# A change to a kernel

A Trainium2 kernel in raw Bass. Each change is traced through the code before it is run; then its result is given, and at the end why.

## The inputs

From the reference program:

~~~python
kernel_name = 'mk_conv_preact_d4_conv_nhwc192_1e7ddb'
~~~

The reference program's inputs, by name, type and shape:

~~~text
x: float32 [4, 64, 64, 192]
L0_conv_in_proj_weight: float32 [768, 192]
L0_conv_out_proj_weight: float32 [192, 384]
L0_conv_x_proj_weight: float32 [4, 44, 384]
L0_conv_dt_projs_weight: float32 [4, 384, 12]
L0_conv_dt_projs_bias: float32 [4, 384]
L0_conv_A_logs: float32 [1536, 16]
L0_conv_Ds: float32 [1536]
L0_conv_out_norm_weight: float32 [384]
L0_conv_out_norm_bias: float32 [384]
L1_conv_in_proj_w: float32 [768, 192]
L1_conv_conv_w: float32 [384, 1, 3, 3]
L1_conv_conv_b: float32 [384]
L1_conv_x_proj_w: float32 [4, 44, 384]
L1_conv_dt_w: float32 [4, 384, 12]
L1_conv_dt_bias: float32 [4, 384]
L1_conv_A_logs: float32 [1536, 16]
L1_conv_Ds: float32 [1536]
L1_conv_ln_w: float32 [384]
L1_conv_ln_b: float32 [384]
L1_conv_out_proj_w: float32 [192, 384]
L2_conv_in_proj_w: float32 [768, 192]
L2_conv_conv_w: float32 [384, 1, 3, 3]
L2_conv_conv_b: float32 [384]
L2_conv_x_proj_weight: float32 [4, 128, 384]
L2_conv_dt_projs_weight: float32 [4, 384, 96]
L2_conv_dt_projs_bias: float32 [4, 384]
L2_conv_A_logs: float32 [1536, 16]
L2_conv_Ds: float32 [1536]
L2_conv_ln_gamma: float32 [384]
L2_conv_ln_beta: float32 [384]
L2_conv_out_proj_w: float32 [192, 384]
L3_conv_in_proj_w: float32 [768, 192]
L3_conv_conv_w: float32 [3, 3, 1, 384]
L3_conv_conv_b: float32 [384]
L3_conv_x_proj_weight: float32 [4, 44, 384]
L3_conv_dt_projs_weight: float32 [4, 384, 12]
L3_conv_dt_projs_bias: float32 [4, 384]
L3_conv_A_logs: float32 [1536, 16]
L3_conv_Ds: float32 [1536]
L3_conv_ln_gamma: float32 [384]
L3_conv_ln_beta: float32 [384]
L3_conv_out_proj_w: float32 [192, 384]
~~~

## The kernel

This version passes the check below. Parts that the changes do not touch are left out, as marked.

~~~python
import numpy as np
import concourse.bass as bass
from concourse import mybir
from contextlib import ExitStack
F32 = mybir.dt.float32
ALU = mybir.AluOpType
ACT = mybir.ActivationFunctionType
AX = mybir.AxisListType
P = 128
IMAGES, H, W = 4, 64, 64
L = H * W
DM, DI, NS, K = 192, 384, 16, 4
GROUPS = 32
CB = 96
NCB = DM // CB
NDB = DI // P
# ... lines 17 to 27 stand in the diff
GN_EPS = 1e-5
LN_EPS = (1e-6, 1e-6, 1e-5, 1e-5)
# ... lines 30 to 52 stand in the diff
        a_neg = sb("a_neg", [P, K, NDB, NS])
        dsum = sb("dsum", [P, NDB])
        gn_mean = sb("gn_mean", [CB, NCB])
        gn_chan = sb("gn_chan", [CB, NCB, 2])
        gn_dev = sb("gn_dev", [CB, NCB])
        gn_sum = sb("gn_sum", [CB, NCB])
        gn_rstd = sb("gn_rstd", [CB, NCB])
        gn_bias = sb("gn_bias", [CB, NCB])
# ... lines 61 to 85 stand in the diff
        out_w = regB[:, o:o + NDB * DM].rearrange("p (d c) -> p d c", d=NDB); o += NDB * DM
        tap_w = regB[:, o:o + PE_TAPS * NDB * P].rearrange("p (k d j) -> p k d j", k=PE_TAPS, d=NDB)
        xn = spare[0:CB, 0:2 * NCB * T].rearrange("p (q c t) -> p q c t", q=2, c=NCB)
# ... lines 89 to 95 left out
        ps = ctx.enter_context(nc.psum_tensor("ps", [P, 8, T], F32))
        xd_dram = [nc.dram_tensor(f"xd_{l}", (K, NCH, RANK[l] + 2 * NS, T), F32).ap() for l in range(3)]
        x_dram = nc.dram_tensor("x_keep", (CB, NCB, L), F32).ap()
        sems = [ctx.enter_context(nc.semaphore(f"s{i}")) for i in range(32)]
        all_sems = range(sems[0].num, sems[-1].num + 1)
        assert [s.num for s in sems] == list(all_sems)
# ... lines 102 to 107 left out
        def in_order(view, k, d, n):
            at = n if k < 2 else n * -1 + (NCH - 1)
            v = view[:, d, :]
            if k % 2 == 0:
                return v[:, bass.ds(at * T, T)]
            return v.rearrange("p (h w) -> p w h", w=W)[:, bass.ds(at * RW, RW), :]
        def as_chunk(tile, k):
            return tile if k % 2 == 0 else tile.rearrange("p (w h) -> p w h", h=H)
        with nc.Block(no_gpsimd_drain=True) as block:
            loaded, = sems[:1]
# ... lines 118 to 130 stand in the diff
             bias_made, tap_made, border, xn_made, in_mm, pad_made, cv_mm, cv_step,
             cv_used, act_own, dve_own, a_made) = sems[:24]
            weights = 32 if last else 64
# ... lines 134 to 137 left out
            with nc.Block(no_gpsimd_drain=True) as block:
                @block.sync
                def _(sp):
                    if l == 0:
                        for h, loaded in enumerate((x_half0, x_half1)):
                            at = slice(h * L // 2, (h + 1) * L // 2)
                            sp.dma_start(xT[:, :, at], image_of(x_in, b)[:, :, at]).then_inc(loaded, 16)
                    sp.dma_start(in_w, w_in[l]).then_inc(in_loaded, 16)
                    sp.dma_start(vec[:], vecs[l]).then_inc(w_ready, 16)
                    sp.dma_start(out_w, w_out[l]).then_inc(w_ready, 16)
# ... lines 148 to 154 stand in the diff
                    if l == 0:
                        sp.wait_ge(x_half0, 16)
                        sp.wait_ge(x_half1, 16)
                    sp.wait_ge(in_loaded, 16)
                    sp.wait_ge(w_ready, weights)
                @block.gpsimd
                def _(pool):
# ... lines 162 to 168 left out
                def _(dve):
# ... lines 170 to 172 left out
                    if l == 0:
                        for h, loaded in enumerate((x_half0, x_half1)):
                            dve.wait_ge(loaded, 16)
                            with dve.Fori(0, NCH // 2) as j:
                                chunk_stats(j + h * (NCH // 2), stats_made)
                        dve.wait_ge(stats_made, NCH * NCB)
# ... lines 179 to 183 left out
                    nc.vector.tensor_scalar(gn_mean[:], ps[0:CB, 6, 0:NCB], -1.0, None,
                                            ALU.mult).then_inc(mean_made, 1)
# ... lines 186 to 290 left out
                def _(pe):
# ... lines 292 to 300 left out
                    with pe.Fori(0, NCH // 2) as j:
                        for q in range(2):
                            c = j * 2 + q
                            pe.wait_ge(xn_made, c * NCB + NCB)
# ... lines 305 to 327 left out
                                        start=tap == 0, stop=tap == PE_TAPS - 1)
                                last_mm.then_inc(cv_mm, 1)
            nc.all_engine_barrier(sems_to_clear=all_sems)
# ... lines 331 to 384 stand in the diff
                            sp.wait_ge(xd_mm, k * NCH + NCH)
# ... lines 386 to 404 stand in the diff
                    def project_x(k, n, bank):
                        if k > 1:
                            pe.wait_ge(xw_loaded, (k - 1) * 16)
                        for d in range(NDB):
                            mm = nc.tensor.matmul(as_chunk(ps[0:M, bank, :], k),
                                                  xp_w[:, k % 2, d, 0:M], in_order(u, k, d, n),
# ... lines 411 to 507 stand in the diff
                    for d in range(NDB):
                        nc.scalar.activation(skip_w[:, d, :], ident[:], ACT.Copy,
                                             scale=dsum[:, d:d + 1])
                    with act.Fori(0, NCH // 2) as j:
                        for q in range(2):
                            n = j * 2 + q
                            act.wait_ge(xd_mm, n + 1)
# ... lines 515 to 632 stand in the diff
            last = l == 3
            (in_loaded, x_half0, x_half1, out_loaded, ys_half, ys_made, ss_half, ss_made,
             stats_made, x_out, xn_made, in_mm, z_made, y_made, mean_mm, yc_made, sq_made, var_mm,
             ln_made, rs_made, yn_made, aff_made, gate_made, out_mm, res_made) = sems[:25]
            XN_FREE, Z_FREE, YC_FREE, RES_FREE = 2, 2, 2, 2
            PAIRS = NCH // 2
            with nc.Block(no_gpsimd_drain=True) as block:
                @block.sync
                def _(sp):
                    if not last:
                        kept = image_of(x_in, b) if l == 0 else x_dram
                        sp.dma_start(in_w, w_in[l]).then_inc(in_loaded, 16)
                        for h, loaded in enumerate((x_half0, x_half1)):
                            at = slice(h * L // 2, (h + 1) * L // 2)
                            sp.dma_start(xT[:, :, at], kept[:, :, at]).then_inc(loaded, 16)
                        sp.dma_start(out_w, w_out[l]).then_inc(out_loaded, 16)
                        for loaded in (in_loaded, x_half0, x_half1, out_loaded):
                            sp.wait_ge(loaded, 16)
# ... lines 651 to 655 left out
                def _(pe):
# ... lines 657 to 659 left out
                    with pe.Fori(0, NCH // 2) as j:
                        for q in range(2):
                            c = j * 2 + q
                            pe.wait_ge(xn_made, c * NCB + NCB)
                            pe.wait_ge(z_made, c + 1)
                            for d in range(NDB):
                                for cb in range(NCB):
                                    mm = nc.tensor.matmul(
# ... lines 668 to 840 left out
                def _(pool):
# ... lines 842 to 855 left out
                    def gate(p):
                        for c in (2 * p, 2 * p + 1):
                            pool.wait_ge(aff_made, c * NDB + NDB)
                            nc.gpsimd.tensor_tensor(yc[:, c % 4], yc[:, c % 4],
                                                    u[:, :, bass.ds(c * T, T)],
                                                    ALU.mult).then_inc(gate_made, 1)
# ... lines 862 to 875 left out
def _blocks(a, blocks, axis):
    s = a.shape
    a = a.reshape(s[:axis] + (blocks, s[axis] // blocks) + s[axis + 1:])
    return np.ascontiguousarray(np.moveaxis(a, axis + 1, 0))
def kernel(**inputs):
# ... lines 881 to 883 left out
    names = (
        dict(i="in_proj_weight", o="out_proj_weight", x="x_proj_weight", t="dt_projs_weight",
             tb="dt_projs_bias", w="out_norm_weight", b="out_norm_bias"),
        dict(i="in_proj_w", o="out_proj_w", x="x_proj_w", t="dt_w", tb="dt_bias", w="ln_w", b="ln_b"),
        dict(i="in_proj_w", o="out_proj_w", x="x_proj_weight", t="dt_projs_weight",
             tb="dt_projs_bias", w="ln_gamma", b="ln_beta"),
        dict(i="in_proj_w", o="out_proj_w", x="x_proj_weight", t="dt_projs_weight",
             tb="dt_projs_bias", w="ln_gamma", b="ln_beta"),
    )
    arrays = {
# ... lines 894 to 899 stand in the diff
    }
    zeros = np.zeros
    for l, n in enumerate(names):
        def of(key):
            return a[f"L{l}_conv_{key}"]
        arrays[f"w_in{l}"] = _blocks(of(n["i"]).T, NCB, 0)
        arrays[f"w_out{l}"] = _blocks(of(n["o"]).T, NDB, 0)
# ... lines 907 to 913 stand in the diff
        if l == 0:
            taps, cb = zeros((P, NDB, TAPS), np.float32), zeros((P, NDB), np.float32)
# ... lines 916 to 922 stand in the diff
    nc = bacc.Bacc("TRN2", target_bir_lowering=False, num_devices=1,
                   dynamic_dma_scratch_size=1024)
# ... lines 925 to 931 stand in the diff
    r = run_bass_kernel_spmd(nc, [{name + "_in": v for name, v in arrays.items()}], core_ids=[0])
    got = np.asarray(r.results[0]["x_out"])
    return np.ascontiguousarray(got.transpose(0, 3, 2, 1)).reshape(IMAGES, H, W, DM)
~~~

## The check

Each version is built for the chip and then run in the instruction-level simulator with its race detector on. The run must end, and the outputs must be finite and agree with the reference within bounds. A version can fail by a data race, a semaphore race, a deadlock, NaN or inf, wrong values, a read of memory that it has not written, or a refusal by the build. The simulator fills memory that was never written with NaN and refuses most reads of bytes that still belong to an earlier tile.

## Change 1, to the kernel above

~~~diff
--- before.py
+++ after.py
@@ -17,11 +17,15 @@
 T = 512
 NCH = L // T
 RW = T // W
-SG = 4
-NG = NS // SG
-ITEMS = NG * NDB
+PAIRS = NS // 2
 RING = 4
-TP = T + 2
+ROWS, RT = 2, 64
+QS = T // (ROWS * RT)
+PE_LAG, PE_Y = 3, 4
+PE_Z, PE_XD, PE_BT, PE_TR = 0, 2, 1, 5
+ACT_IN, ACT_LOG, ACT_XD, ACT_Y, ACT_TR = 0, 1, 3, 4, 6
+DVE_DT, DVE_DIAG = 1, (2, 3)
+POOL_DTU = 1
 PW = W + 2
 TAPS = 9
 PE_TAPS = 4
@@ -30,23 +34,26 @@
 RANK = (12, 12, 96)
 MAX_LOG = 83.0
 LN_SLACK = 2.0 ** -23
-V_DTB = 0
-V_D = V_DTB + K * NDB
+V_D = 0
 V_ALOG = V_D + K * NDB
 V_LNW = V_ALOG + K * NDB * NS
 V_LNB = V_LNW + NDB
 V_CB = V_LNB + NDB
 V_TAP = V_CB + NDB
 V_ALL = V_TAP + NDB * TAPS
+B_SCAN = (2 * RING + 4 + 2 + 1 + 2 + 1 + 1 + 3 + 1) * T
+B_OUT = NCB * 2 * DI + NDB * DM + 2 * NDB * T + 2 * T + NCB * NCH * 6
+B_ALL = max(B_SCAN, B_OUT)
 def wait(eng, sem, value):
     if not (isinstance(value, int) and value <= 0):
         eng.wait_ge(sem, value)
-def build(nc, x_in, ident_in, group_in, ones_in, w_in, w_out, w_xp, w_dt, vecs, out):
+def build(nc, x_in, ident_in, fold_in, group_in, ones_in, w_in, w_out, w_xp, w_dt, vecs, out):
     ctx = ExitStack()
     with ctx:
         def sb(name, shape):
             return ctx.enter_context(nc.sbuf_tensor(name, shape, F32))
         ident = sb("ident", [P, P])
+        fold = sb("fold", [P, RT])
         group_mean = sb("group_mean", [CB, CB])
         chan_mean = sb("chan_mean", [P, P])
         vec = sb("vec", [P, V_ALL])
@@ -61,25 +68,30 @@
         ln_eps = sb("ln_eps", [P, 1])
         gn_eps = sb("gn_eps", [CB, 1])
         xp_w = sb("xp_w", [P, 2, NDB, P])
-        dt_w = sb("dt_w", [CB, 2, DI])
+        dt_w = sb("dt_w", [P, 2, DI])
         u = sb("u", [P, NDB, L])
         pad = sb("pad", [P, NDB, PW * PW])
         y_acc = pad[:, :, 0:L]
         skip_w = pad[:, :, L:L + P]
-        regA = sb("regA", [P, 2 * 2 * SG * T + RING * SG * TP])
-        regB = sb("regB", [P, 2 * 2 * NDB * T + T + 2 * 2 * T + 2 * SG * TP])
+        regA = sb("regA", [P, 2 * QS * PAIRS * 2 * RT + NS * T])
+        regB = sb("regB", [P, B_ALL])
         xT = regA[0:CB, 0:NCB * L].rearrange("p (c t) -> p c t", c=NCB)
         spare = regA[:, NCB * L:2 * NCB * L]
-        bc = regA[:, 0:4 * SG * T].rearrange("p (q b n t) -> p q b n t", q=2, b=2, n=SG)
-        ring = regA[:, 4 * SG * T:].rearrange("p (r n t) -> p r n t", r=RING, n=SG)
-        runs = slice(1, 1 + T)
         o = 0
-        dt = regB[:, o:o + 2 * NDB * T].rearrange("p (q d t) -> p q d t", q=2, d=NDB); o += 2 * NDB * T
-        dtu = regB[:, o:o + 2 * NDB * T].rearrange("p (q d t) -> p q d t", q=2, d=NDB); o += 2 * NDB * T
+        diag = regA[:, o:o + 2 * QS * PAIRS * 2 * RT].rearrange("p (c q g t) -> p c q g t", c=2, q=QS, g=PAIRS); o += 2 * QS * PAIRS * 2 * RT
+        c_all = regA[:, o:o + NS * T].rearrange("p (g s t) -> p g s t", g=PAIRS, s=2)
+        o = 0
+        dt = regB[:, o:o + 2 * T].rearrange("p (q t) -> p q t", q=2); o += 2 * T
+        dtu = regB[:, o:o + T]; o += T
+        dtuT = regB[:, o:o + 2 * T].rearrange("p (u q d) -> p u q d", u=2, q=QS); o += 2 * T
         dts = regB[:, o:o + T]; o += T
-        sp_t = regB[:, o:o + 4 * T].rearrange("p (q s t) -> p q s t", q=2, s=2); o += 4 * T
-        decays = regB[:, o:o + 2 * SG * TP].rearrange("p (q s t) -> p q s t", q=2, s=SG)
-        xd_sb2 = regB[:, 0:2 * T].rearrange("p (q t) -> p q t", q=2)
+        brow = regB[0:NS, o:o + T]; o += T
+        sp_t = regB[:, o:o + 3 * T].rearrange("p (s t) -> p s t", s=3); o += 3 * T
+        xd_out = regB[:, o:o + T]; o += T
+        decays = regB[:, o:o + 4 * T].rearrange("p (q s t) -> p q s t", q=2, s=2); o += 4 * T
+        ring = regB[:, o:o + 2 * RING * T].rearrange("p (r s t) -> p r s t", r=RING, s=2); o += 2 * RING * T
+        assert o == B_SCAN
+        xd_sb2 = dt
         carry = sb("carry", [P, NDB, NS])
         o = 0
         in_w = regB[0:CB, o:o + NCB * 2 * DI].rearrange("p (c e) -> p c e", c=NCB); o += NCB * 2 * DI
@@ -118,13 +130,16 @@
             @block.sync
             def _(sp):
                 sp.dma_start(ident[:], ident_in).then_inc(loaded, 16)
+                sp.dma_start(fold[:], fold_in).then_inc(loaded, 16)
                 sp.dma_start(group_mean[:], group_in).then_inc(loaded, 16)
                 sp.dma_start(chan_mean[:], ones_in).then_inc(loaded, 16)
-                sp.wait_ge(loaded, 48)
+                sp.wait_ge(loaded, 64)
             @block.vector
             def _(dve):
                 nc.vector.memset(gn_eps[:], GN_EPS)
         nc.all_engine_barrier(sems_to_clear=all_sems)
+        def chunk_of(k, n, half_n):
+            return k, n, half_n, k * NCH + n
         def norm_conv(l, b):
             conv, last = l > 0, l == 3
             (x_half0, x_half1, stats_made, in_loaded, w_ready, x_saved, sum_made, sum_mm, mean_made, sq_made, var_mm, rstd_made,
@@ -148,7 +163,7 @@
                     if not last:
                         M = RANK[l] + 2 * NS
                         sp.dma_start(xp_w[:, :, :, 0:M], w_xp[l][:, 0:2]).then_inc(w_ready, 16)
-                        sp.dma_start(dt_w[0:RANK[l]], w_dt[l][:, 0:2]).then_inc(w_ready, 16)
+                        sp.dma_start(dt_w[0:RANK[l] + 1], w_dt[l][:, 0:2]).then_inc(w_ready, 16)
                     if l in (1, 2):
                         sp.dma_start(x_dram, xT).then_inc(x_saved, 16)
                         sp.wait_ge(x_saved, 16)
@@ -331,54 +346,65 @@
         def scan(l):
             R = RANK[l]
             M = R + 2 * NS
-            (bc_q0, bc_q1, dts_loaded, padded, xd_mm, xd_copied, xd_pre, xd_stored, z_mm, z_read,
-             sp_abs, sp_exp, sp_ready, sp_half, dt_made, dtu_made, b_made, a_made, scanned,
-             carried, g_made, y_mm, y_kept, xw_loaded, dw_loaded) = sems[:25]
-            bc_loaded = (bc_q0, bc_q1)
-            Y_BANK, X_BANK = 4, 7
-            PADS = 4
+            (c_q0, c_q1, c_q2, c_q3, dts_loaded, brow_loaded, ones_set, xd_mm, xd_copied, xd_pre, xd_stored,
+             z_mm, sp_abs, sp_exp, sp_ln, sp_half, dt_made, dtu_made, tr_mm, dtT_made, bt_mm, diag_made,
+             a_made, b_made, scanned, carried, g_made, y_mm, y_kept, xw_loaded, dw_loaded) = sems[:31]
+            c_loaded = (c_q0, c_q1, c_q2, c_q3)
+            Y_BANK, Z_BANK, T_BANK = 4, 6, 7
             PRE_FREE = 2
             COPIED = PRE_FREE + NCH
-            PE_Z = 0
-            ACT_SP = (3, 5, 7)
-            DVE_SP = (5, 7, 9)
-            POOL_SP = (None, 8, 10)
-            PE_XD, ACT_XD = 5, 10
-            PE_Y = 3 * NDB
-            ACT_Y = (2, 3, 4)
-            def chunk(k, n, half):
-                return k, n, half, k * NCH + n
+            LAST = chunk_of(K - 1, NCH - 1, NCH // 2 - 1)
             def chunks(eng, step):
                 for k in range(K):
-                    before = chunk(k - 1, NCH - 1, NCH // 2 - 1) if k else None
-                    after = chunk(k + 1, 0, 0) if k + 1 < K else None
-                    step(chunk(k, 0, 0), before, chunk(k, 1, 0), 0)
+                    before = chunk_of(k - 1, NCH - 1, NCH // 2 - 1) if k else None
+                    after = chunk_of(k + 1, 0, 0) if k + 1 < K else None
+                    step(chunk_of(k, 0, 0), before, chunk_of(k, 1, 0), 0)
                     with eng.Fori(0, NCH // 2 - 1) as j:
-                        c = [chunk(k, j * 2 + i, j + i // 2) for i in range(4)]
+                        c = [chunk_of(k, j * 2 + i, j + i // 2) for i in range(4)]
                         step(c[1], c[0], c[2], 1)
                         step(c[2], c[1], c[3], 0)
-                    step(chunk(k, NCH - 1, NCH // 2 - 1), chunk(k, NCH - 2, NCH // 2 - 1), after, 1)
+                    step(chunk_of(k, NCH - 1, NCH // 2 - 1), chunk_of(k, NCH - 2, NCH // 2 - 1), after, 1)
             def xd_of(k, n):
                 return xd_dram[l][k][bass.ds(n, 1)].rearrange("o m t -> (o m) t")
-            def make_dtu(eng, c, d, par):
-                k, n, _, S = c
-                eng.wait_ge(dt_made, S * NDB + d + 1)
-                eng.tensor_tensor(as_chunk(dtu[:, par, d, :], k), as_chunk(dt[:, par, d, :], k),
-                                  in_order(u, k, d, n), ALU.mult).then_inc(dtu_made, 1)
+            def behind(this, before, d, g, lag):
+                at = d * PAIRS + g - lag
+                c = this if at >= 0 else before
+                return c and (c, *divmod(at % (NDB * PAIRS), PAIRS))
+            def following(this, after, d):
+                return (this, d + 1) if d + 1 < NDB else after and (after, 0)
+            def unit(c, d):
+                return c[3] * NDB + d
+            def half(c, d, g):
+                return (c[3] * NDB + d) * PAIRS + g
+            def par_of(c, par, this, d):
+                return (par + (c is not this) + d) % 2
             with nc.Block(no_gpsimd_drain=True) as block:
                 @block.sync
                 def _(sp):
-                    def load_dts(c):
+                    def load_rows(c):
                         k, n, _, S = c
+                        wait(sp, bt_mm, S)
+                        for i in range(ROWS):
+                            src = xd_of(k, n)[R:R + NS, i * (T // ROWS):(i + 1) * (T // ROWS)]
+                            sp.dma_start(brow.rearrange("m (q i r) -> m i q r", i=ROWS, q=QS)[:, i],
+                                         src.rearrange("m (q r) -> m q r", q=QS)).then_inc(brow_loaded, 16)
                         wait(sp, z_mm, NDB * S)
                         sp.dma_start(dts[0:R], xd_of(k, n)[0:R]).then_inc(dts_loaded, 16)
+                    def load_c(c, g):
+                        k, n, _, _ = c
+                        src = xd_of(k, n)[R + NS + 2 * g:R + NS + 2 * g + 2]
+                        sp.dma_start(c_all[:, g], src.partition_broadcast(P)).then_inc(c_loaded[g % 4], 16)
                     sp.sem_inc(xd_pre, 16 * PRE_FREE)
                     for n in range(NCH):
                         sp.wait_ge(xd_copied, PRE_FREE + n + 1)
                         sp.wait_ge(xd_pre, (PRE_FREE + n) * 16)
                         sp.dma_start(xd_of(0, n), xd_sb2[0:M, n % 2, :]).then_inc(xd_pre, 16)
                     sp.wait_ge(xd_pre, (PRE_FREE + NCH) * 16)
-                    load_dts(chunk(0, 0, 0))
+                    sp.wait_ge(ones_set, 1)
+                    load_rows(chunk_of(0, 0, 0))
+                    for g in range(PAIRS):
+                        wait(sp, c_loaded[g % 4], g // 4 * 16)
+                        load_c(chunk_of(0, 0, 0), g)
                     def step(this, before, after, par):
                         k, n, _, S = this
                         if isinstance(n, int) and n == 0 and 0 < k < K - 1:
@@ -386,19 +412,15 @@
                             sp.dma_start(xp_w[:, (k + 1) % 2, :, 0:M], w_xp[l][:, k + 1]
                                          ).then_inc(xw_loaded, 16)
                             sp.wait_ge(z_mm, NDB * k * NCH)
-                            sp.dma_start(dt_w[0:R, (k + 1) % 2], w_dt[l][:, k + 1]
+                            sp.dma_start(dt_w[0:R + 1, (k + 1) % 2], w_dt[l][:, k + 1]
                                          ).then_inc(dw_loaded, 16)
                         if after:
                             if after[0]:
                                 sp.wait_ge(xd_stored, (after[3] - NCH + 1) * 16)
-                            load_dts(after)
-                        for g in range(NG):
-                            wait(sp, b_made, (S * NG + g - 1) * NDB)
-                            wait(sp, g_made, (S * NG + g - 1) * NDB)
-                            src = xd_of(k, n)[R:M].rearrange("(b g n) t -> g b n t", b=2, g=NG)[g]
-                            for b in range(2):
-                                sp.dma_start(bc[:, g % 2, b], src[b].partition_broadcast(P)
-                                             ).then_inc(bc_loaded[g % 2], 16)
+                            load_rows(after)
+                            for g in range(PAIRS):
+                                sp.wait_ge(g_made, half(this, NDB - 1, g) + 1)
+                                load_c(after, g)
                     chunks(sp, step)
                 @block.tensor
                 def _(pe):
@@ -411,97 +433,141 @@
                                                   start=d == 0, stop=d == NDB - 1)
                         mm.then_inc(xd_mm, 1)
                     def project_dt(c, d):
-                        k, n, half, S = c
-                        wait(pe, z_read, (S - 1) * NDB + d + 1)
+                        k, n, _, S = c
+                        wait(pe, dt_made, unit(c, d))
                         if d == 0:
                             if k > 1:
                                 pe.wait_ge(dw_loaded, (k - 1) * 16)
                             pe.wait_ge(dts_loaded, (S + 1) * 16)
-                        nc.tensor.matmul(ps[:, d, :], dt_w[0:R, k % 2, d * P:(d + 1) * P],
-                                         dts[0:R], start=True, stop=True).then_inc(z_mm, 1)
+                        nc.tensor.matmul(ps[:, Z_BANK, :], dt_w[0:R + 1, k % 2, d * P:(d + 1) * P],
+                                         dts[0:R + 1], start=True, stop=True).then_inc(z_mm, 1)
+                    def turn_b(c):
+                        S = c[3]
+                        pe.wait_ge(brow_loaded, (S + 1) * ROWS * 16)
+                        for q in range(QS):
+                            mm = nc.tensor.matmul(ps[:, T_BANK, q * NS:(q + 1) * NS],
+                                                  brow[:, q * P:(q + 1) * P], ident[0:NS, 0:NS],
+                                                  start=True, stop=True)
+                        mm.then_inc(bt_mm, 1)
+                    def turn_dtu(c, d):
+                        pe.wait_ge(dtu_made, unit(c, d) + 1)
+                        for q in range(QS):
+                            mm = nc.tensor.transpose(ps[:, T_BANK, q * P:(q + 1) * P],
+                                                     dtu[:, q * P:(q + 1) * P],
+                                                     ident[:])
+                        mm.then_inc(tr_mm, 1)
+                    def inputs(c, d, g, up, cp):
+                        J = half(c, d, g)
+                        if g == 0:
+                            pe.wait_ge(dtT_made, unit(c, d) + 1)
+                        if d == 0:
+                            pe.wait_ge(diag_made, (c[3] + 1) * QS)
+                        wait(pe, scanned, 2 * (J - 1))
+                        for q in range(QS):
+                            for i in range(ROWS):
+                                at = slice(i * RT, (i + 1) * RT)
+                                mm = nc.tensor.matmul(ps[:, 2 * (g % 2) + i, q * 2 * RT:(q + 1) * 2 * RT],
+                                                      dtuT[at, up, q, :], diag[at, cp, q, g],
+                                                      start=True, stop=True)
+                        mm.then_inc(b_made, 1)
+                    def sums(c, d, g, up):
+                        k, n, _, S = c
+                        U, J = unit(c, d), half(c, d, g)
+                        bank = Y_BANK + up
+                        if g == 0:
+                            wait(pe, y_kept, U - 1)
+                        if g == PE_Y:
+                            if k == 0:
+                                w, src = skip_w[:, d, :], u
+                            else:
+                                w, src = ident[:], y_acc
+                                pe.wait_ge(y_kept, U - NDB + 1)
+                            nc.tensor.matmul(as_chunk(ps[:, bank, :], k), w,
+                                             in_order(src, k, d, n), start=False, stop=False)
+                        pe.wait_ge(g_made, J + 1)
+                        for s in range(2):
+                            mm = nc.tensor.matmul(ps[:, bank, :], ident[:], ring[:, g % RING, s],
+                                                  start=g == 0 and s == 0,
+                                                  stop=g == PAIRS - 1 and s == 1)
+                        mm.then_inc(y_mm, 1)
                     with pe.Fori(0, NCH // 2) as j:
                         for q in range(2):
                             n = j * 2 + q
                             pe.wait_ge(xd_copied, n + 1)
                             project_x(0, n, 3 + 4 * q)
-                    for d in range(NDB):
-                        project_dt(chunk(0, 0, 0), d)
+                    first = chunk_of(0, 0, 0)
+                    pe.wait_ge(xd_copied, COPIED)
+                    turn_b(first)
+                    project_dt(first, 0)
+                    pe.wait_ge(diag_made, QS)
+                    turn_dtu(first, 0)
                     def step(this, before, after, par):
                         k, n, _, S = this
-                        for i in range(ITEMS):
-                            g, d = divmod(i, NDB)
-                            if after and i == PE_Z:
-                                for dn in range(NDB):
-                                    project_dt(after, dn)
-                            if i == PE_XD and k + 1 < K:
-                                pe.wait_ge(xd_copied, S + COPIED)
-                                project_x(k + 1, n, X_BANK)
-                            if g == 0:
-                                wait(pe, y_kept, (S - 1) * NDB + d + 1)
-                            if i - d == PE_Y:
-                                if k == 0:
-                                    w, src = skip_w[:, d, :], u
-                                else:
-                                    w, src = ident[:], y_acc
-                                    pe.wait_ge(y_kept, S * NDB)
-                                nc.tensor.matmul(as_chunk(ps[:, Y_BANK + d, :], k), w,
-                                                 in_order(src, k, d, n), start=False, stop=False)
-                            pe.wait_ge(g_made, S * ITEMS + i + 1)
-                            for s in range(SG):
-                                mm = nc.tensor.matmul(ps[:, Y_BANK + d, :], ident[:],
-                                                      ring[:, i % RING, s, runs],
-                                                      start=g == 0 and s == 0,
-                                                      stop=g == NG - 1 and s == SG - 1)
-                            mm.then_inc(y_mm, 1)
+                        for d in range(NDB):
+                            nxt = following(this, after, d)
+                            for g in range(PAIRS):
+                                inputs(this, d, g, (par + d) % 2, par)
+                                if (old := behind(this, before, d, g, PE_LAG)):
+                                    sums(*old, par_of(old[0], par, this, old[1]))
+                                if nxt and g == PE_Z:
+                                    project_dt(*nxt)
+                                if d == 0 and g == PE_XD and k + 1 < K:
+                                    pe.wait_ge(dtT_made, unit(this, 0) + 1)
+                                    project_x(k + 1, n, T_BANK)
+                                if d == 1 and g == PE_BT and after:
+                                    pe.wait_ge(dtT_made, unit(this, 1) + 1)
+                                    turn_b(after)
+                                if nxt and g == PE_TR:
+                                    if d == 0 and k + 1 < K:
+                                        pe.wait_ge(xd_copied, COPIED + S + 1)
+                                    elif d == 1 and after:
+                                        pe.wait_ge(diag_made, (S + 2) * QS)
+                                    pe.wait_ge(dtT_made, unit(this, d) + 1)
+                                    turn_dtu(*nxt)
                     chunks(pe, step)
+                    for g in range(PAIRS - PE_LAG, PAIRS):
+                        sums(LAST, NDB - 1, g, (1 + NDB - 1) % 2)
                 @block.scalar
                 def _(act):
-                    def softplus(c, d, part, par):
+                    def softplus_in(c, d):
+                        U = unit(c, d)
+                        act.wait_ge(z_mm, U + 1)
+                        wait(act, dt_made, U)
+                        nc.scalar.activation(sp_t[:, 0], ps[:, Z_BANK, :], ACT.Relu).then_inc(sp_abs, 1)
+                        nc.scalar.activation(sp_t[:, 1], ps[:, Z_BANK, :], ACT.Abs).then_inc(sp_abs, 1)
+                    def softplus_log(c, d):
+                        U = unit(c, d)
+                        act.wait_ge(sp_abs, 2 * U + 2)
+                        nc.scalar.activation(ps[:, Z_BANK, :], sp_t[:, 1], ACT.Exp,
+                                             scale=-1.0).then_inc(sp_exp, 1)
+                        act.wait_ge(sp_exp, U + 1)
+                        nc.scalar.activation(sp_t[:, 2], ps[:, Z_BANK, :], ACT.Ln,
+                                             bias=1.0).then_inc(sp_ln, 1)
+                    def keep_turned(c, d, up):
+                        U = unit(c, d)
+                        act.wait_ge(tr_mm, U + 1)
+                        wait(act, b_made, (U - 1) * PAIRS)
+                        nc.scalar.activation(dtuT[:, up].rearrange("p q d -> p (q d)"), ps[:, T_BANK, :],
+                                             ACT.Copy).then_inc(dtT_made, 1)
+                    def keep_last(c, d, g):
+                        act.wait_ge(scanned, 2 * half(c, d, g) + 2)
+                        nc.scalar.activation(carry[:, d, 2 * g:2 * g + 2],
+                                             ring[:, g % RING, :, T - 1 if c[0] < 2 else 0],
+                                             ACT.Copy).then_inc(carried, 1)
+                    def make_decays(c, d, g, up):
+                        J = half(c, d, g)
+                        if g == 0:
+                            act.wait_ge(dt_made, unit(c, d) + 1)
+                        wait(act, scanned, 2 * (J - 1))
+                        for s in range(2):
+                            nc.scalar.activation(
+                                decays[:, g % 2, s], dt[:, up, :], ACT.Exp,
+                                scale=a_neg[:, c[0], d, 2 * g + s:2 * g + s + 1]).then_inc(a_made, 1)
+                    def keep_y(c, d, up):
                         k, n, _, S = c
-                        t = sp_t[:, (par + d) % 2]
-                        bias = vec[:, V_DTB + k * NDB + d:V_DTB + k * NDB + d + 1]
-                        z = S * NDB + d
-                        if part == 0:
-                            act.wait_ge(z_mm, z + 1)
-                            wait(act, dt_made, z - 1)
-                            if d == 0:
-                                wait(act, xd_stored, ((K - 1) * NCH if k == K - 1 and not (
-                                    isinstance(n, int) and n == 0) else S - 1) * 16)
-                            nc.scalar.activation(t[:, 0, :], ps[:, d, :], ACT.Abs,
-                                                 bias=bias).then_inc(sp_abs, 1)
-                            nc.scalar.activation(dt[:, par, d, :], ps[:, d, :], ACT.Relu,
-                                                 bias=bias).then_inc(z_read, 1)
-                        elif part == 1:
-                            act.wait_ge(sp_abs, z + 1)
-                            nc.scalar.activation(t[:, 0, :], t[:, 0, :], ACT.Exp,
-                                                 scale=-1.0).then_inc(sp_exp, 1)
-                        else:
-                            act.wait_ge(sp_exp, z + 1)
-                            nc.scalar.activation(t[:, 1, :], t[:, 0, :], ACT.Ln,
-                                                 bias=1.0).then_inc(sp_ready, 1)
-                    def keep_last(c, i):
-                        g, d = divmod(i, NDB)
-                        act.wait_ge(padded, PADS + c[3] * ITEMS + i + 1)
-                        nc.scalar.activation(carry[:, d, g * SG:(g + 1) * SG],
-                                             ring[:, i % RING, :, T if c[0] < 2 else 1],
-                                             ACT.Copy).then_inc(carried, 1)
-                    def start_runs(c, i):
-                        k, n, _, S = c
-                        g, d = divmod(i, NDB)
-                        if isinstance(n, int) and n == 0:
-                            if S == 0 and i == 0:
-                                act.wait_ge(padded, PADS)
-                            last = decays[:, i % 2, :, 0]
-                        else:
-                            act.wait_ge(carried, (S - 1) * ITEMS + i + 1)
-                            last = carry[:, d, g * SG:(g + 1) * SG]
-                        nc.scalar.activation(ring[:, i % RING, :, 0 if k < 2 else TP - 1], last,
-                                             ACT.Copy).then_inc(padded, 1)
-                    def keep_y(c, d):
-                        k, n, _, S = c
-                        act.wait_ge(y_mm, S * ITEMS + ITEMS - NDB + d + 1)
+                        act.wait_ge(y_mm, half(c, d, PAIRS - 1) + 1)
                         nc.scalar.activation(in_order(y_acc, k, d, n),
-                                             as_chunk(ps[:, Y_BANK + d, :], k),
+                                             as_chunk(ps[:, Y_BANK + up, :], k),
                                              ACT.Copy).then_inc(y_kept, 1)
                     nc.scalar.preload_act_table_set("natural_log_exp_and_others")
                     act.sem_inc(xd_copied, PRE_FREE)
@@ -515,118 +581,122 @@
                             act.wait_ge(xd_pre, (n + 1) * 16)
                             nc.scalar.activation(xd_sb2[0:M, q, :], ps[0:M, 3 + 4 * q, :],
                                                  ACT.Copy).then_inc(xd_copied, 1)
-                    for d in range(NDB):
-                        for part in range(3):
-                            softplus(chunk(0, 0, 0), d, part, 0)
+                    first = chunk_of(0, 0, 0)
+                    softplus_in(first, 0)
+                    softplus_log(first, 0)
+                    keep_turned(first, 0, 0)
                     def step(this, before, after, par):
                         k, n, _, S = this
-                        for i in range(ITEMS):
-                            g, d = divmod(i, NDB)
-                            if g == 0:
-                                act.wait_ge(dt_made, S * NDB + d + 1)
-                            wait(act, scanned, S * ITEMS + i - 1)
-                            if i >= 2:
-                                keep_last(this, i - 2)
-                            elif before:
-                                keep_last(before, i - 2 + ITEMS)
-                            start_runs(this, i)
-                            for s in range(SG):
-                                nc.scalar.activation(
-                                    decays[:, i % 2, s, runs], dt[:, par, d, :], ACT.Exp,
-                                    scale=a_neg[:, k, d, g * SG + s:g * SG + s + 1]).then_inc(a_made, 1)
-                            if before and i in ACT_Y:
-                                keep_y(before, ACT_Y.index(i))
-                            if after:
-                                for dn, at in enumerate(ACT_SP):
-                                    if i - at in range(3):
-                                        softplus(after, dn, i - at, 1 - par)
-                            if k + 1 < K and i == ACT_XD:
-                                act.wait_ge(xd_mm, S + NCH + 1)
-                                act.wait_ge(dt_made, (S + 1) * NDB + 2)
-                                nc.scalar.activation(sp_t[0:M, par, 0, :], ps[0:M, X_BANK, :],
-                                                     ACT.Copy).then_inc(xd_copied, 1)
-                            if k + 1 < K and i == ACT_XD + 1:
-                                act.wait_ge(xd_copied, S + COPIED + 1)
-                                act.dma_start(xd_of(k + 1, n), sp_t[0:M, par, 0, :]).then_inc(xd_stored, 16)
+                        for d in range(NDB):
+                            nxt = following(this, after, d)
+                            np_ = nxt and par_of(nxt[0], par, this, nxt[1])
+                            for g in range(PAIRS):
+                                if (old := behind(this, before, d, g, 2)):
+                                    keep_last(*old)
+                                make_decays(this, d, g, (par + d) % 2)
+                                if nxt and g == ACT_IN:
+                                    softplus_in(*nxt)
+                                if nxt and g == ACT_LOG:
+                                    softplus_log(*nxt)
+                                if d == 0 and k + 1 < K and g == ACT_XD:
+                                    act.wait_ge(xd_mm, S + NCH + 1)
+                                    wait(act, xd_stored, S * 16)
+                                    nc.scalar.activation(xd_out[0:M], ps[0:M, T_BANK, :],
+                                                         ACT.Copy).then_inc(xd_copied, 1)
+                                if d == 0 and k + 1 < K and g == ACT_XD + 1:
+                                    act.wait_ge(xd_copied, COPIED + S + 1)
+                                    act.dma_start(xd_of(k + 1, n), xd_out[0:M]).then_inc(xd_stored, 16)
+                                if g == ACT_Y and (old := behind(this, before, d, 0, PAIRS)):
+                                    keep_y(old[0], old[1], par_of(old[0], par, this, old[1]))
+                                if nxt and g == ACT_TR:
+                                    keep_turned(*nxt, np_)
                     chunks(act, step)
-                    end = chunk(K - 1, NCH - 1, NCH // 2 - 1)
-                    for i in (ITEMS - 2, ITEMS - 1):
-                        act.wait_ge(scanned, end[3] * ITEMS + i + 1)
-                        keep_last(end, i)
-                    for d in range(NDB):
-                        keep_y(end, d)
+                    for g in (PAIRS - 2, PAIRS - 1):
+                        keep_last(LAST, NDB - 1, g)
+                    keep_y(LAST, NDB - 1, NDB % 2)
                 @block.vector
                 def _(dve):
-                    def guard(c, d, par):
-                        t = sp_t[:, (par + d) % 2]
-                        dve.wait_ge(sp_ready, c[3] * NDB + d + 1)
-                        nc.vector.scalar_tensor_tensor(t[:, 1, :], t[:, 1, :], LN_SLACK, t[:, 0, :],
+                    def make_dt(c, d, up):
+                        U = unit(c, d)
+                        dve.wait_ge(sp_ln, U + 1)
+                        nc.vector.scalar_tensor_tensor(ps[:, Z_BANK, :], sp_t[:, 2], LN_SLACK, ps[:, Z_BANK, :],
                                                        ALU.add, ALU.min).then_inc(sp_half, 1)
-                    def make_dt(c, d, par):
-                        t = sp_t[:, (par + d) % 2]
-                        dve.wait_ge(sp_half, c[3] * NDB + d + 1)
-                        nc.vector.tensor_tensor(dt[:, par, d, :], t[:, 1, :], dt[:, par, d, :],
+                        dve.wait_ge(sp_half, U + 1)
+                        wait(dve, a_made, 2 * PAIRS * (U - 1))
+                        nc.vector.tensor_tensor(dt[:, up, :], ps[:, Z_BANK, :], sp_t[:, 0],
                                                 ALU.add).then_inc(dt_made, 1)
+                    def make_diag(c, q, cp):
+                        S = c[3]
+                        dve.wait_ge(bt_mm, S + 1)
+                        wait(dve, b_made, (S - 1) * NDB * PAIRS)
+                        bt = ps[:, T_BANK, q * NS:(q + 1) * NS].rearrange("p (g o s) -> p g o s", o=1, s=2)
+                        eye = fold[:].rearrange("p (o t s) -> p o t s", o=1, s=1)
+                        nc.vector.tensor_tensor(diag[:, cp, q].rearrange("p g (t s) -> p g t s", s=2),
+                                                eye.to_broadcast([P, PAIRS, RT, 2]),
+                                                bt.to_broadcast([P, PAIRS, RT, 2]),
+                                                ALU.mult).then_inc(diag_made, 1)
+                    def scans(c, d, g):
+                        k, n, _, S = c
+                        J = half(c, d, g)
+                        b = ps[:, 2 * (g % 2):2 * (g % 2) + 2, :].rearrange("p i (t s) -> p s (i t)", s=2)
+                        dve.wait_ge(b_made, J + 1)
+                        wait(dve, y_mm, J - RING + 1)
+                        begun = isinstance(n, int) and n == 0
+                        if not begun:
+                            dve.wait_ge(carried, J - NDB * PAIRS + 1)
+                        for s in range(2):
+                            dve.wait_ge(a_made, 2 * J + s + 1)
+                            way = slice(None) if k < 2 else slice(None, None, -1)
+                            at = 2 * g + s
+                            nc.vector.tensor_tensor_scan(
+                                ring[:, g % RING, s, way], decays[:, g % 2, s, way], b[:, s, way],
+                                0.0 if begun else carry[:, d, at:at + 1], ALU.mult, ALU.add).then_inc(scanned, 1)
+                    def weigh(c, d, g):
+                        S = c[3]
                         if d == 0:
-                            make_dtu(dve, c, 0, par)
-                    def make_input(c, i, par):
-                        g, d = divmod(i, NDB)
-                        k, n, _, S = c
-                        if g == 0:
-                            dve.wait_ge(dtu_made, S * NDB + d + 1)
-                        if d == 0:
-                            dve.wait_ge(bc_loaded[g % 2], (S * 2 + g // 2 + 1) * 32)
-                        wait(dve, y_mm, S * ITEMS + i - RING + 1)
-                        nc.vector.tensor_tensor(
-                            ring[:, i % RING, :, runs], dtu[:, par, d:d + 1, :].to_broadcast([P, SG, T]),
-                            bc[:, g % 2, 0], ALU.mult).then_inc(b_made, 1)
-                    for edge in (0, TP - 1):
-                        nc.vector.memset(ring[:, :, :, edge], 0.0).then_inc(padded, 1)
-                        nc.vector.memset(decays[:, :, :, edge], 0.0).then_inc(padded, 1)
-                    for d in range(NDB):
-                        guard(chunk(0, 0, 0), d, 0)
-                        make_dt(chunk(0, 0, 0), d, 0)
-                    make_input(chunk(0, 0, 0), 0, 0)
+                            dve.wait_ge(c_loaded[g % 4], (S * 2 + g // 4 + 1) * 16)
+                        dve.wait_ge(carried, half(c, d, g) + 1)
+                        nc.vector.tensor_tensor(ring[:, g % RING], ring[:, g % RING], c_all[:, g],
+                                              ALU.mult).then_inc(g_made, 1)
+                    nc.vector.memset(dts[:], 1.0).then_inc(ones_set, 1)
+                    first = chunk_of(0, 0, 0)
+                    for q in range(QS):
+                        make_diag(first, q, 0)
+                    make_dt(first, 0, 0)
                     def step(this, before, after, par):
-                        k, n, _, S = this
-                        for i in range(ITEMS):
-                            g, d = divmod(i, NDB)
-                            dve.wait_ge(b_made, S * ITEMS + i + 1)
-                            dve.wait_ge(padded, PADS + S * ITEMS + i + 1)
-                            dve.wait_ge(a_made, (S * ITEMS + i + 1) * SG)
-                            h = ring[:, i % RING].rearrange("p n t -> p (n t)")
-                            decay = decays[:, i % 2].rearrange("p n t -> p (n t)")
-                            if k >= 2:
-                                h, decay = h[:, ::-1], decay[:, ::-1]
-                            nc.vector.tensor_tensor_scan(h, decay, h, 0.0, ALU.mult,
-                                                         ALU.add).then_inc(scanned, 1)
-                            if i + 1 < ITEMS:
-                                make_input(this, i + 1, par)
-                            elif after:
-                                make_input(after, 0, 1 - par)
-                            if after:
-                                for dn, at in enumerate(DVE_SP):
-                                    if i == at:
-                                        guard(after, dn, 1 - par)
-                                    if i == at + 1:
-                                        make_dt(after, dn, 1 - par)
+                        for d in range(NDB):
+                            nxt = following(this, after, d)
+                            for g in range(PAIRS):
+                                scans(this, d, g)
+                                if (old := behind(this, before, d, g, 1)):
+                                    weigh(*old)
+                                if nxt and g == DVE_DT:
+                                    make_dt(*nxt, par_of(nxt[0], par, this, nxt[1]))
+                                if d == 1 and after and g in DVE_DIAG:
+                                    for q in range(2):
+                                        make_diag(after, DVE_DIAG.index(g) * 2 + q, 1 - par)
                     chunks(dve, step)
+                    weigh(LAST, NDB - 1, PAIRS - 1)
                 @block.gpsimd
                 def _(pool):
-                    for d in range(1, NDB):
-                        make_dtu(pool, chunk(0, 0, 0), d, 0)
+                    def make_dtu(c, d, up):
+                        k, n, _, S = c
+                        U = unit(c, d)
+                        pool.wait_ge(dt_made, U + 1)
+                        wait(pool, tr_mm, U)
+                        at = in_order(u, k, d, n)
+                        at = (at.rearrange("p (i q r) -> p i q r", i=ROWS, q=QS) if k % 2 == 0 else
+                              at.rearrange("p (i q) r -> p i q r", i=ROWS))
+                        nc.gpsimd.tensor_tensor(dtu.rearrange("p (q i r) -> p i q r", i=ROWS, q=QS),
+                                                dt[:, up, :].rearrange("p (i q r) -> p i q r", i=ROWS, q=QS),
+                                                at, ALU.mult).then_inc(dtu_made, 1)
+                    make_dtu(chunk_of(0, 0, 0), 0, 0)
                     def step(this, before, after, par):
-                        S = this[3]
-                        for i in range(ITEMS):
-                            g, d = divmod(i, NDB)
-                            if d == 0:
-                                pool.wait_ge(bc_loaded[g % 2], (S * 2 + g // 2 + 1) * 32)
-                            pool.wait_ge(carried, S * ITEMS + i + 1)
-                            nc.gpsimd.tensor_tensor(ring[:, i % RING, :, runs],
-                                                    ring[:, i % RING, :, runs],
-                                                    bc[:, g % 2, 1], ALU.mult).then_inc(g_made, 1)
-                            if after and i in POOL_SP:
-                                make_dtu(pool, after, POOL_SP.index(i), 1 - par)
+                        for d in range(NDB):
+                            nxt = following(this, after, d)
+                            for g in range(PAIRS):
+                                if nxt and g == POOL_DTU:
+                                    make_dtu(*nxt, par_of(nxt[0], par, this, nxt[1]))
                     chunks(pool, step)
             nc.all_engine_barrier(sems_to_clear=all_sems)
         def out_proj(l, b):
@@ -894,6 +964,7 @@
         "x": np.ascontiguousarray(
             a["x"].reshape(-1, L, NCB, CB).transpose(0, 3, 2, 1))[:IMAGES],
         "ident": np.eye(P, dtype=np.float32),
+        "fold": np.tile(np.eye(RT, dtype=np.float32), (P // RT, 1)),
         "group_mean": np.kron(np.eye(CB * GROUPS // DM), np.full((DM // GROUPS,) * 2,
                               GROUPS / DM)).astype(np.float32),
         "chan_mean": np.full((P, P), 1.0 / DI, np.float32),
@@ -907,7 +978,8 @@
         if l < 3:
             arrays[f"w_xp{l}"] = np.ascontiguousarray(
                 _blocks(of(n["x"]), NDB, 2).transpose(0, 1, 3, 2))
-            arrays[f"w_dt{l}"] = np.ascontiguousarray(of(n["t"]).transpose(2, 0, 1))
+            arrays[f"w_dt{l}"] = np.ascontiguousarray(np.concatenate(
+                [of(n["t"]).transpose(2, 0, 1), of(n["tb"]).reshape(1, K, DI)], axis=0))
             skip = _blocks(of("Ds").reshape(K, DI), NDB, 1)
         else:
             skip = _blocks(of("Ds").reshape(DI, K).T, NDB, 1)
@@ -916,7 +988,7 @@
         else:
             cw = of("conv_w").reshape(TAPS, DI).T if l == 3 else of("conv_w").reshape(DI, TAPS)
             taps, cb = _blocks(cw, NDB, 0), _blocks(of("conv_b"), NDB, 0)
-        parts = (_blocks(of(n["tb"]), NDB, 1), skip, _blocks(of("A_logs").reshape(K, DI, NS), NDB, 1),
+        parts = (skip, _blocks(of("A_logs").reshape(K, DI, NS), NDB, 1),
                  _blocks(of(n["w"]), NDB, 0), _blocks(of(n["b"]), NDB, 0), cb, taps)
         arrays[f"vec{l}"] = np.ascontiguousarray(
             np.concatenate([p.reshape(P, -1) for p in parts], axis=1))
@@ -925,7 +997,7 @@
     ap = {name: nc.dram_tensor(name + "_in", v.shape, mybir.dt.from_np(v.dtype),
                                kind="ExternalInput").ap() for name, v in arrays.items()}
     out = nc.dram_tensor("x_out", (IMAGES, CB, NCB, L), F32, kind="ExternalOutput").ap()
-    build(nc, ap["x"], ap["ident"], ap["group_mean"], ap["chan_mean"],
+    build(nc, ap["x"], ap["ident"], ap["fold"], ap["group_mean"], ap["chan_mean"],
           [ap[f"w_in{l}"] for l in range(4)], [ap[f"w_out{l}"] for l in range(4)],
           [ap[f"w_xp{l}"] for l in range(3)], [ap[f"w_dt{l}"] for l in range(3)],
           [ap[f"vec{l}"] for l in range(4)], out)
~~~

### Trace

1. The hunks in order.
   - Constants: item groups of four states become `PAIRS = 8`, with `QS = 512/(2*64) = 4`, and new schedule slots `PE_*`, `ACT_*`, `DVE_*`, `POOL_DTU`.
   - Parameter layout: `V_DTB` goes and `V_D = 0`. `B_SCAN`, `B_OUT` and `B_ALL` size regB. `fold` is added.
   - SBUF: `dt_w` gets P rows. regA holds `diag` and `c_all`. regB holds `dt`, `dtu`, `dtuT`, `dts`, `brow`, `sp_t`, `xd_out`, `decays`, `ring`; `xd_sb2 = dt`.
   - Setup block: a fourth DMA on `loaded`, wait 64. In norm_conv the `dt_w` load takes R+1 rows.
   - scan: 31 semaphores. Banks 0-3 hold scan inputs, 4-5 Y, 6 Z, 7 turned data. All five engine programs are rewritten.
   - Host: `fold`, bias appended to `w_dt`, `tb` dropped from `vec`.

2. Space and counts. regA is 2\*4\*8\*128 + 16\*512 = 16384 floats, against 16416 before, and `spare` ends at exactly 16384. regB is 23\*512 = 11776, against 12816. `B_OUT` is 1536+576+3072+1024+96 = 6304, below that. `dt_w` keeps its bytes per partition. `fold` adds 256 bytes and `vec` shrinks, so the total falls. The semaphore tuple names 4+7+11+9 = 31, matching `sems[:31]` of 32.

3. Bias row: who writes row R of `dts`? `memset(dts[:], 1.0).then_inc(ones_set, 1)` writes it, and `sp.wait_ge(ones_set, 1)` precedes the load into `dts[0:R]`. PE reads `dts[0:R + 1]` after `dts_loaded`. Row R of `dt_w` comes from the concatenated bias. For R=96 that is 97 rows, which fits. Closed.

4. Layout of B. `brow` column q\*128+i\*64+r holds time i\*256+q\*64+r. `turn_b` puts it on partition i\*64+r, columns q\*16+s of bank 7. Pool writes `dtu` in the same (q i r) order, and `turn_dtu` gives `dtuT[(i r), q, d]`. `diag` is `fold[p,t]*bt[p,g,s]`, with fold nonzero at t = p%64. The matmul with `at = slice(i*64,(i+1)*64)` yields dtu\*B at bank 2\*(g%2)+i, column q\*128+2t+s. The DVE view `p s (i t)` has strides 512 and 2 with 256 t's, so it merges and returns time i\*256+q\*64+t. The values agree.

5. PSUM rules. Do the two row tiles share a bank? i=0 uses only banks 0 and 2, i=1 only 1 and 3, so the PSUM page's row-tile warning is not met. Repeated `start=True` in one bank clears bits but not data, and none of those columns accumulates. A Y group starts at g=0, s=0 and the rest accumulate, with one group per bank. GpSimd touches only SBUF. `scalar_tensor_tensor` and the scan each take one PSUM input, and writes are fp32.

6. Bank 6. PE waits `dt_made >= U`; ACT reads twice, waits `sp_abs >= 2U+2`, writes Exp, waits `sp_exp`, reads for Ln. DVE waits `sp_ln`, then `sp_half`, then increments `dt_made`. The next PE write waits on that. Every pair is ordered.

7. Bank 7 within chunk S. At d=0,g=2 `project_x` follows `dtT_made`, and `turn_dtu` at g=5 waits `xd_copied >= COPIED+S+1`. At d=1,g=1 `turn_b` follows `dtT_made`; `turn_dtu` at g=5 waits `diag_made >= (S+2)*4`. At d=2 only `dtT_made` is needed. In the prologue `turn_b` waits for all 10 copies. Closed.

8. Ring, decays and carry. Half J uses slot g%4 and waits `y_mm >= J-3`, so half J-4 is summed. Decays and input banks wait `scanned >= 2(J-1)`, covering J-2. `keep_last` follows both scans of its half, and `weigh` follows `carried`. `dt` reuse: unit U waits `a_made >= 16(U-1)`; Pool's read of U-2 is earlier through `dtu_made`, `tr_mm`, `dtT_made`, `b_made`. For `y_acc`, PE waits `y_kept >= U-2`, which covers the same d of chunk S-1.

9. Can the engines lock? At unit U, g=0, PE emits z for U+1 after `sums(J-3)`; ACT consumes it at g=0 and 1, DVE makes dt at g=1, Pool dtu, PE turns it at g=5, ACT copies at g=6. DVE's `weigh(J)` at step J+1 needs `keep_last(J)` at ACT step J+2, which needs only scan J. SP's row load for chunk S+1 follows `g_made` of the last pair of S-1, reached early in S, before `turn_b` at d=1. No cycle appears; the tails do the last three sums, two carries, one weigh and one keep.

10. DMA semaphores. `brow_loaded`: both halves are counted together as 32, and the next pair waits `bt_mm`. `dts_loaded`: the next load waits `z_mm >= 3S`, after its consumer. `xd_stored`: ACT waits S\*16 before the next. These close.

11. `c_loaded` has four semaphores for eight pairs, so g=0 and g=4 share `c_q0`. In the prologue `wait(sp, c_loaded[g % 4], g // 4 * 16)` makes load 4 wait for load 0: `c_q0` is 16 before the second DMA, and DVE's first wait, 16, can be met only by load 0.

12. In `step` the corresponding lines are `sp.wait_ge(g_made, half(this, NDB - 1, g) + 1)` and `load_c(after, g)`. For S=0: load 0 of chunk 1 goes out at `g_made >= 17`, load 4 at `g_made >= 21`. Does `g_made >= 21` imply that load 0 has landed? Halves 16 to 20 belong to chunk 0, d=2, and their `weigh` has no `c_loaded` wait, since that stands under `if d == 0`. Scans, carries and sums of those halves never wait on the new C data.

13. The first reader of load 0 is `weigh(after, 0, 0)`, waiting `c_q0 >= (1*2+0+1)*16 = 48`. DVE reaches it after `weigh` of half 20, so load 4 can already be in flight. `c_q0` stands at 32 after chunk 0; loads 0 and 4 can each supply +1s toward 48, leaving part of load 0 unlanded. The DMA page of the Trainium skill describes exactly this: two DMAs in flight sharing one semaphore fill the count, and one queue gives no completion order. The same holds for g=1/5, 2/6, 3/7.

14. Could the next chunk's reuse mend it? Load 0 of S+2 follows `g_made` of S+1, d=2, after the full count 64 for load 4, so chunks do not mix. Within a chunk nothing orders the two increments.

15. Ranking. Layout, space, PSUM and engine order all close. What remains is the `c_loaded` sharing in every chunk after the first: the wait for pairs 0-3 can be met by increments of pairs 4-7. On a lucky schedule the values would still be right, because four halves usually give the first DMA time; but the order is absent, and a semaphore check is forecast to report it before any wrong value. The doubt is whether the detector counts same-queue DMAs as ordered.

Verdict before the run: it fails with a semaphore race (chance of passing: 27 in 100).

### Result

The version failed with a semaphore race.

~~~text
SemaphoreRace: DVE (I-13259) waits for semaphore $100 s0 >= 48, which can be met by SP (I-436) (incremented it to 48) and also by SP (I-444) (incremented it to 64): on hardware the wait may pass after either.
~~~

## Trying a fix

Steps 11 to 13 found it: `s0` is `c_q0`, the wait for 48 is `weigh` for pair 0 of chunk 1, and I-436 (to 48) and I-444 (to 64) are loads 0 and 4. The prologue's wait between paired loads is missing in `step`.

~~~diff
--- before.py
+++ after.py
@@ -421,4 +421,5 @@
                             for g in range(PAIRS):
                                 sp.wait_ge(g_made, half(this, NDB - 1, g) + 1)
+                                sp.wait_ge(c_loaded[g % 4], (after[3] * 2 + g // 4) * 16)
                                 load_c(after, g)
                     chunks(sp, step)
~~~

For chunk 1 the new line makes load 4 wait until `c_q0` is 48, so its increment is ordered after those the DVE wait counts; pairs 1/5, 2/6 and 3/7 follow likewise. Loads 0 to 3 wait for a count already due from the previous chunk. The wait depends only on DMAs issued earlier, so it adds no cycle and no space. The main risk is a second fault hidden by the first race, in left-out lines or in the rewritten scan. Chance of passing: 77 in 100.

The patched version passed the check.

The run confirms that the added wait closes the race and that no other fault within the check's reach lay behind it; the patched version was not run on a chip. It cures the fault. It gives up overlap between the two loads of a semaphore, and a blocked SP also holds back later loads. For loads 0 to 3 the wait is already met. One semaphore for each of the eight pairs would need four more, and `sems[:31]` leaves one of the 32 in `sems` spare, so that list would have to grow.

## Why change 1 failed

A wait for a count of DMA increments is sound only if each increment it does not count is ordered after the wait or after the increments it counts; the Trainium skill's DMA page adds that two DMAs in flight on one semaphore can fill the count early. Before the change, `wait(sp, b_made, ...)` and `wait(sp, g_made, ...)` held each reload until the group two before it had been used. A chip could read stale C rows.

The trace in hindsight. The verdict was right, and steps 11 to 13 decided it: a guarded prologue, and a shared semaphore left unguarded in `step`. Step 7 is wrong in "all 10 copies": `COPIED` is 10, but two of those counts come from `act.sem_inc(xd_copied, PRE_FREE)`, so `turn_b` waits for eight copies, which are all of them; its conclusion stands. The result settles step 15's doubt: DMA increments on one queue are not taken as ordered. The patched version shows that the layout, banks and engine order of steps 4 to 9 pass in the simulator.

To carry over. When several DMAs share a semaphore, check for each wait that every DMA that it does not count is ordered after the wait, or after the DMAs that it counts, in the steady loop as well as the prologue. DMAs that one wait counts together, such as the two halves of `brow`, may be in flight at once.
